# A change to a kernel

A Trainium2 kernel in Tile. Each change is traced through the code before it is run; then its result is given, and at the end why.

## The inputs

From the reference program:

~~~python
kernel_name = 'mk_hybrid_d1_jaxref_r4_ea9ce1'
~~~

The reference program's inputs, by name, type and shape:

~~~text
L0_attn_a_x: float32 [4, 1024, 512]
L0_attn_a_in_proj_w: float32 [2192, 512]
L0_attn_a_conv_w: float32 [1152, 4]
L0_attn_a_conv_b: float32 [1152]
L0_attn_a_dt_bias: float32 [16]
L0_attn_a_A_log: float32 [16]
L0_attn_a_D: float32 [16]
L0_attn_a_norm_w: float32 [1024]
L0_attn_a_out_proj_w: float32 [512, 1024]
L0_attn_b_in_proj_w: float32 [512, 2368]
L0_attn_b_conv_w: float32 [1280, 4]
L0_attn_b_conv_b: float32 [1280]
L0_attn_b_A_log: float32 [64]
L0_attn_b_D: float32 [64]
L0_attn_b_dt_bias: float32 [64]
L0_attn_b_norm_w: float32 [1024]
L0_attn_b_out_proj_w: float32 [1024, 512]
L0_ffn_in_gamma: float32 [512]
L0_ffn_in_beta: float32 [512]
L0_ffn_agg_w: float32 [512, 512]
L0_ffn_agg_b: float32 [512]
L0_ffn_pn_gamma: float32 [512]
L0_ffn_pn_beta: float32 [512]
L0_ffn_d1_w: float32 [512, 2048]
L0_ffn_d1_b: float32 [2048]
L0_ffn_d2_w: float32 [2048, 512]
L0_ffn_d2_b: float32 [512]
L0_ffn_bc_w: float32 [512, 512]
L0_ffn_bc_b: float32 [512]
L0_ffn_gate_w: float32 [512, 512]
L0_ffn_gate_b: float32 [512]
L0_ffn_out_gamma: float32 [512]
L0_ffn_out_beta: float32 [512]
~~~

## The kernel

This version passes the check below. Parts that the changes do not touch are left out, as marked.

~~~python
from contextlib import ExitStack
import concourse.bass as bass
import concourse.tile as tile
from concourse import mybir
from concourse.masks import make_identity
from concourse._compat import with_exitstack
F32 = mybir.dt.float32
BF16 = mybir.dt.bfloat16
F16 = mybir.dt.float16
AF = mybir.ActivationFunctionType
ALU = mybir.AluOpType
PSUM = bass.MemoryType.PSUM
P = 128
GC = 2
GT = GC * P
D = 512
KD = D // P
E = 1024
KE = E // P
FF = 2048
KF = FF // P
TAPS = 4
HIST = TAPS - 1
A_MIN = -200.0
A_SCALE = 2.0**-40
A_LOG_MAX = 88.0
A_ROUND = 1.5 * 2.0**15
LO_SCALE = 2.0**10
LOG_TERMS = [0.24393907, 0.21398561, 0.28620207, 0.3999871, 0.6666668, 2.0]
MASKED = -(2.0**15)
class Mixer:
    def __init__(self, name, heads, state, c_at, mup_z, mup_conv, eps, norm_after_gate):
        self.name = name
        self.heads = heads
        self.head = E // heads
        self.state = state
# ... lines 37 to 41 left out
        self.tiles = self.conv // P
# ... lines 43 to 46 left out
        self.cols = self.dt0 + heads
        self.c_tile, self.c_part = c_at
MIX_A = Mixer("a", 16, 64, (KE, 64), 1.0, 1.0, 1e-6, True)
MIX_B = Mixer("b", 64, 128, (KE + 1, 0), 0.25, 0.5, 1e-5, False)
# ... lines 51 to 88 left out
):
    nc = tc.nc
    NB, S, _ = x.shape
    NCH = S // P
    NT = NB * NCH
    const = ctx.enter_context(tc.tile_pool(name="const", bufs=1))
    xp = ctx.enter_context(tc.tile_pool(name="xp", bufs=6, reuse_waits="tile"))
    dr = ctx.enter_context(tc.tile_pool(name="dr", bufs=1, space=bass.MemoryType.DRAM))
    wts = ctx.enter_context(tc.tile_pool(name="wts", bufs=1))
    pp = ctx.enter_context(tc.tile_pool(name="pp", bufs=2, reuse_waits="tile"))
# ... lines 99 to 101 left out
    for part in ("a", "f", "b"):
        streams.append([dr.tile([P, D], F32, tag=f"x{part}{i}", name=f"x{part}{i}") for i in range(NT)])
    streams.append([out_rows[i] for i in range(NT)])
    def load_x(src, i, name):
        t = xp.tile([P, D], F32, tag="x", name=name)
        nc.sync.dma_start(t, src[i])
        return t
    def load_big(tag, shape, src, name, parts):
        t = wts.tile(shape, F32, tag=tag, name=name)
        v = src.rearrange("(k p) n -> p k n", p=P)
        for i, (k0, k1, n0, n1) in enumerate(parts):
            eng = nc.sync if i % 2 == 0 else nc.gpsimd
            eng.dma_start(t[:, k0:k1, n0:n1], v[:, k0:k1, n0:n1])
        return t
    first_x = [load_x(x_rows, i, f"x_first{i}") for i in range(GC)]
    ident = const.tile([P, P], F32, tag="ident", name="ident")
    make_identity(nc, ident)
    ones = const.tile([P, P], F32, tag="ones", name="ones")
    nc.vector.memset(ones, 1.0)
    le = const.tile([P, P], F32, tag="le", name="le")
# ... lines 122 to 124 left out
    gt = const.tile([P, P], F32, tag="gt", name="gt")
# ... lines 126 to 128 left out
    later = const.tile([P, P], BF16, tag="later", name="later")
    nc.vector.tensor_scalar(later, le, 1.0, -MASKED, ALU.subtract, ALU.mult)
    ident16 = const.tile([P, P], BF16, tag="ident16", name="ident16")
    nc.vector.tensor_copy(ident16, ident)
    neg_half = const.tile([P, 1], F32, tag="neg_half", name="neg_half")
    nc.vector.memset(neg_half, -0.5)
    cols = const.tile([P, 4 * KD + KF], F32, tag="cols", name="cols")
    ing, inb, png, pnb = (cols[:, n * KD : (n + 1) * KD] for n in range(4))
    d1b = cols[:, 4 * KD :]
    gam, bet = (pp.tile([P, D], F32, tag=tag, name=tag, bufs=1) for tag in ("gam", "bet"))
    def rsqrt(v):
        nc.gpsimd.tensor_tensor(v, v, neg_half[: v.shape[0]], ALU.pow)
    def layer_stats(pool, src, eps, tag, name, out=None):
        n = src.shape[0]
        st = pool.tile([P, 6], F32, tag=f"st_{tag}", name=f"st_{name}")
        nc.vector.bn_stats(st[:n], src)
        mv = pool.tile([P, 2], F32, tag=f"mv_{tag}", name=f"mv_{name}") if out is None else out
        nc.vector.bn_aggr(mv[:n], st[:n])
        nc.vector.tensor_scalar_add(mv[:n, 1:2], mv[:n, 1:2], eps)
        rsqrt(mv[:n, 1:2])
        return mv[:n]
    def normalize(dst, src, mv):
        nc.vector.tensor_scalar(dst, src, mv[:, 0:1], mv[:, 1:2], ALU.subtract, ALU.mult)
    def load_shared():
        for t, v in ((ing, in_gamma), (inb, in_beta), (png, pn_gamma), (pnb, pn_beta), (d1b, d1_b)):
            nc.gpsimd.dma_start(t, v)
        for t, v in ((gam, out_gamma), (bet, out_beta)):
            nc.gpsimd.dma_start(t, v.partition_broadcast(P))
    def mixer(m, in_w, conv_w, conv_b, dt_bias, A_log, Dv, norm_w, out_w, src, dst, first, stats, last_steps={}):
        NH, HD, N = m.heads, m.head, m.state
        HB = 4
        HT = P // HD
        HALF = NH // 2
        CT = max(HD, 32)
        CG = P // CT
        HC = CT // HD
        HW = 2 * HC - 1
        TS = NH // 16
        HP = max(NH, 32)
        LB = 4
        SH = P // N
        SW = E // SH
        NE = 2 * NH + NH // SH
        def state_at(half):
            return (slice(half * N, half * N + N), slice(0, 512)) if SH == 2 else (slice(0, N), slice(half * 512, half * 512 + 512))
        stack = ExitStack()
        with stack:
            wk = stack.enter_context(tc.tile_pool(name=f"wk_{m.name}", bufs=1, reuse_waits="tile"))
            sm = stack.enter_context(tc.tile_pool(name=f"sm_{m.name}", bufs=2, reuse_waits="tile"))
            p_mm = stack.enter_context(tc.tile_pool(name=f"mm_{m.name}", bufs=7, space=PSUM))
            p_y = stack.enter_context(tc.tile_pool(name=f"y_{m.name}", bufs=1, space=PSUM))
            dram = stack.enter_context(tc.tile_pool(name=f"cs_{m.name}", bufs=2, space=bass.MemoryType.DRAM))
            def mm(name):
                return p_mm.tile([P, 512], F32, tag="mm", name=name)
            cuts = [(m.z0, 256), (m.bc0, m.cols), (m.h0, m.h0 + 512), (m.h0 + 512, m.bc0), (256, m.h0)]
            w_in = load_big(
                "w1", [P, KD, m.cols], in_w, f"w_in_{m.name}", [(0, KD, n0, n1) for n0, n1 in cuts]
            )
            q = nc.scalar if first else nc.sync
            Ab = wk.tile([P, NH], F32, tag="Ab", name=f"Ab_{m.name}")
            q.dma_start(Ab, A_log.partition_broadcast(P))
            cw = wk.tile([P, m.tiles, TAPS], F32, tag="cw", name=f"cw_{m.name}")
            q.dma_start(cw, conv_w)
            cb = wk.tile([P, m.tiles], F32, tag="cb", name=f"cb_{m.name}")
            q.dma_start(cb, conv_b)
            dtb = wk.tile([P, NH], F32, tag="dtb", name=f"dtb_{m.name}")
            q.dma_start(dtb, dt_bias.partition_broadcast(P))
            nw = wk.tile([P, KE], F32, tag="nw", name=f"nw_{m.name}")
            nc.sync.dma_start(nw, norm_w)
            Dc = wk.tile([P, KE], F32, tag="Dc", name=f"Dc_{m.name}")
# ... lines 199 to 213 left out
            hdts = [
                wk.tile([P, NH // HC, HW, HD], F32, tag=f"hdt{i}", name=f"hdt_{m.name}_{i}") for i in range(2)
# ... lines 216 to 220 left out
            flags = wk.tile([P, 2 * HB + 3], F32, tag="flags", name=f"flags_{m.name}")
# ... lines 222 to 235 left out
            for i in range(2):
                past = wk.tile([P, TS, P], F16, tag=f"past{i}", name=f"past_{m.name}_{i}")
# ... lines 238 to 241 left out
                upto = wk.tile([P, TS, HB, P], F16, tag=f"upto{i}", name=f"upto_{m.name}_{i}")
# ... lines 243 to 254 left out
            sign = wk.tile([P, 1], F32, tag="sign", name=f"sign_{m.name}")
# ... lines 256 to 259 left out
            def catch_up():
                while later_on:
                    later_on.pop(0)()
            small = []
            def large(*args, **kw):
                nc.tensor.matmul(*args, **kw)
                if small:
                    small.pop(0)()
            def finish(part):
                while any(p is part for p, _ in pending):
                    small.pop(0)()
            pending = []
            def defer(part, steps, first=False):
                runs = []
                for n, step in enumerate(steps):
                    last = n == len(steps) - 1
                    if last:
                        pending.append((part, None))
                    def run(step=step, last=last):
                        step()
                        if last:
                            pending[:] = [p for p in pending if p[0] is not part]
                    runs.append(run)
                small[:] = runs + small if first else small + runs
            class Group:
                def __init__(self, b, g):
                    self.b, self.g = b, g
                    self.tag = f"{m.name}_{b}_{g}"
                    self.xs = []
                    self.early = {}
                    for c in range(GC):
                        i = b * NCH + g * GC + c
                        self.xs.append(first[i] if i < len(first) else load_x(src, i, f"x_{self.tag}_{c}"))
                    tiles = [b * NCH + g * GC + c for c in range(GC)]
                    self.steps = [last_steps[i](i, x) for i, x in zip(tiles, self.xs) if i in last_steps]
            def norm(f, prev):
                tag = f.tag
                mv = sm.tile([P, GC, 3], F32, tag="mv_x", name=f"mv_{tag}")
                def measure(c):
                    st = sm.tile([P, 6], F32, tag="st_x", name=f"st_{tag}_{c}")
                    nc.vector.bn_stats(st, f.xs[c])
                    nc.vector.bn_aggr(mv[:, c, 0:2], st)
                    nc.vector.tensor_scalar_add(mv[:, c, 1:2], mv[:, c, 1:2], 1e-5)
                    rsqrt(mv[:, c, 1:2])
# ... lines 304 to 317 left out
                for c in range(GC):
                    nc.vector.scalar_tensor_tensor(mv[:, c, 2:3], mv[:, c, 0:1], -1.0, mv[:, c, 1:2], ALU.mult, ALU.mult)
                    xn = wk.tile([P, D], F32, tag="xn", name=f"xn_{tag}_{c}", bufs=2)
# ... lines 321 to 326 left out
                xnT = f.xnT = wk.tile([P, KD, HIST + GT], F32, tag="xnT", name=f"xnT_{tag}", bufs=3)
# ... lines 328 to 331 left out
                def turn(c, k, tps={}):
                    if k == 0:
                        tps[c] = mm(f"tpx_{tag}_{c}")
                    nc.tensor.transpose(tps[c][:, k * P : (k + 1) * P], xns[c][:, k * P : (k + 1) * P], ident)
                    if k == KD - 1:
                        nc.scalar.copy(
                            xnT[:, :, HIST + c * P : HIST + (c + 1) * P], tps[c].rearrange("p (k t) -> p k t", k=KD)
                        )
                defer(xnT, [lambda c=c, k=k: turn(c, k) for c in range(GC) for k in range(KD)])
                yield
            def front(f, behind):
# ... lines 343 to 345 left out
                f.Bc = wk.tile([N, GT], F32, tag="Bc", name=f"Bc_{tag}", bufs=2)
                f.Cc = wk.tile([P, GT], F32, tag="Cc", name=f"Cc_{tag}", bufs=2)
                f.hs = []
                us = {}
                def convolve(j):
# ... lines 351 to 359 left out
                    u = us[j] = wk.tile([P, GT], F32, tag="u", name=f"u_{tag}_{j}", bufs=3)
# ... lines 361 to 367 left out
                def silu(j):
                    u = us.pop(j)
                    th = wk.tile([P, GT], F32, tag="th", name=f"th_{tag}_{j}", bufs=2)
# ... lines 371 to 381 left out
                    if j % 2 == 0:
                        f.hs.append(wk.tile([P, 2, GT], F32, tag="h", name=f"h_{tag}_{j}", bufs=8))
                    nc.vector.scalar_tensor_tensor(f.hs[-1][:, j % 2, :], th, 1.0, u, ALU.add, ALU.mult)
                v = sm.tile([P, GC, NH], F32, tag="v", name=f"v_{tag}", bufs=1)
                pds = []
                def project_dt(c, k):
                    if k == 0:
                        pds.append(mm(f"pd_{tag}_{c}"))
                    nc.tensor.matmul(
                        pds[c][:, :NH],
                        xnT[:, k, HIST + c * P : HIST + (c + 1) * P],
                        w_in[:, k, m.dt0 : m.dt0 + NH],
                        start=(k == 0),
                        stop=(k == KD - 1),
                    )
                    if k == KD - 1:
                        nc.vector.tensor_add(v[:, c, :], pds[c][:, :NH], dtb)
# ... lines 399 to 401 left out
                def gate(n):
# ... lines 403 to 415 left out
                    if q == 1:
                        tz = wk.tile([P, 512], F32, tag="t2k", name=f"tz_{tag}_{rr}", bufs=4)
                        nc.scalar.activation(tz, pz, AF.Tanh, scale=gc)
                        later_on.append(lambda: gated(pz, tz))
                def gated(pz, tz):
                    z = wk.tile([P, 2, GT], F32, tag="z", name=f"z_{tag}_{len(f.zs)}", bufs=7)
                    nc.vector.scalar_tensor_tensor(z.rearrange("p e t -> p (e t)"), tz, 1.0, pz, ALU.add, ALU.mult)
                    f.zs.append(z)
                def softplus():
                    finish(v)
                    dt = f.dt = sm.tile([P, GC, NH], F32, tag="dt", name=f"dt_{tag}")
# ... lines 427 to 429 left out
                    exu = wk.tile([P, 512], F32, tag="t2k", name=f"exu_{tag}", bufs=4)
# ... lines 431 to 446 left out
                    a = f.a = sm.tile([P, GC, NH], F32, tag="a", name=f"a_{tag}")
                    nc.vector.tensor_mul(a, dt, Ab.unsqueeze(1).to_broadcast([P, GC, NH]))
                    nc.vector.tensor_scalar(a, a, A_MIN * A_SCALE, 1.0 / A_SCALE, ALU.max, ALU.mult)
                    parts = wk.tile([P, 512], F32, tag="t2k", name=f"parts_{tag}", bufs=4)
# ... lines 451 to 459 left out
                    for c in range(GC):
                        nc.tensor.matmul(
                            pcs[: 2 * HP, c * P : (c + 1) * P],
                            parts[:, c, :, :].rearrange("p i h -> p (i h)"),
                            le,
                            start=True,
                            stop=True,
                        )
                    rows = slice(0, 2 * HP)
                    ncs = wk.tile([P, 512], F32, tag="t2k", name=f"ncs_{tag}", bufs=4)
                    two = wk.tile([P, 2, GT], F16, tag="two", name=f"two_{tag}")
                    nc.scalar.activation(ncs[rows, :GT], pcs[rows, :GT], AF.Identity, scale=sign[rows])
                    nc.scalar.activation(two[rows, 0], pcs[rows, :GT], AF.Identity, scale=sign[rows])
                    nc.vector.tensor_sub(two[rows, 1], ncs[rows, :GT], two[rows, 0])
                    f.cs = dram.tile([GC, 2 * HP // 4, 2, 4, P], F16, tag="cs", name=f"csd_{tag}")
                    for c in range(GC):
                        for j in range(2):
                            nc.sync.dma_start(f.cs[c, :, j], two[rows, j, c * P : (c + 1) * P])
                    yield
                order = [*range(KE, m.tiles), *range(KE)]
                steps = [("gate", n) for n in range(2)] + [("conv", n) for n in range(3)]
                steps += [("gate", n) for n in (2, 3)] + [("conv", n) for n in range(3, len(order))]
                steps += [("gate", n) for n in range(4, 8)]
                more = norm(behind, f if behind.b == f.b else None) if behind is not None else iter(())
                soft = softplus()
                for at, (kind, n) in enumerate(steps):
# ... lines 486 to 500 left out
                yield 0.0
            def heads_of(ap):
                return ap.rearrange("p (h d) -> p h d", d=HD)
            def over_head(ap, parts, n):
                return ap.unsqueeze(2).to_broadcast([parts, n, HD])
            def packed(t, n):
                return t[:, n, 0::2, :]
            def lay_sums(f, c):
                k = f.b * NCH + f.g * GC + c
                past, upto = pasts[k % 2], sums[k % 2]
                upto = upto.rearrange("(r w) t h l -> r w t h l", w=32)
                for i in range(2):
                    rows = f.cs[c, i * HP // 4 : (i * HP + NH) // 4].rearrange("(t r) j h l -> t r j h l", r=4)
                    for j in range(2):
                        nc.sync.dma_start(upto[:, 10 * i + j], rows[:, :, j].rearrange("t r h l -> r t h l"))
                    for r in range(4):
                        p0 = 32 * r + 10 * i + 2
                        nc.sync.dma_start(past[p0 : p0 + 2 * HB], rows[:, r].rearrange("t j h l -> (j h) t l"))
            state = {"S": None, "tail": iter(())}
            def tail(f, c, sqs):
                i = f.b * NCH + f.g * GC + c
                tag = f"{m.name}_{i}"
                cols = slice(c * P, (c + 1) * P)
                pout = mm(f"pout_{tag}")
                ssq = mm(f"ssq_{tag}")
                for e in range(KE):
                    on = dict(start=(e == 0), stop=(e == KE - 1))
                    nc.tensor.matmul(pout, f.hs[e // 2][:, e % 2, cols], w_out[:, e, :], **on)
                    if e >= KE - 2:
                        nc.tensor.matmul(
                            ssq[:, 0:1], sqs[0][:, e - KE + 2, :], ones[:, 0:1], start=(e == KE - 2), stop=(e == KE - 1)
                        )
                po = wk.tile([P, D], F32, tag="t2k", name=f"out_{tag}", bufs=4)
                rs = sm.tile([P, 1], F32, tag="rs", name=f"rs_{tag}", bufs=1)
                def leave():
                    nc.scalar.copy(po, pout)
                    nc.vector.tensor_scalar(rs, ssq[:, 0:1], 1.0 / E, m.eps, ALU.mult, ALU.add)
                    rsqrt(rs)
                later_on.append(leave)
                yield
                nc.vector.tensor_scalar_mul(rs, rs, gc)
                nc.vector.scalar_tensor_tensor(f.xs[c], po, rs, f.xs[c], ALU.mult, ALU.add)
                later_on.append(lambda: nc.scalar.dma_start(dst[i], f.xs[c]))
                layer_stats(sm, f.xs[c], 1e-5, "g", f"g{tag}", out=stats[:, i, 0:2])
                later_on.append(
                    lambda: nc.vector.scalar_tensor_tensor(
                        stats[:, i, 2:3], stats[:, i, 0:1], -1.0, stats[:, i, 1:2], ALU.mult, ALU.mult
                    )
                )
                yield
            def prologue(f, c):
                i = f.b * NCH + f.g * GC + c
                tag = f"{m.name}_{i}"
                cols = slice(c * P, (c + 1) * P)
                hdt = hdts[i % 2]
                got = {}
                def turn(half, q):
                    if q == 0:
                        got["tp"] = mm(f"tph_{tag}_{half}")
                    tp = got["tp"]
                    nc.tensor.transpose(tp[:, q * P : (q + 1) * P], f.hs[half * 2 + q // 2][:, q % 2, cols], ident)
                    if q < 3:
                        return
                    n = slice(half * HALF // HC, (half + 1) * HALF // HC)
                    nc.vector.tensor_mul(
                        packed(hdt, n),
                        tp.rearrange("p (n u d) -> p n u d", u=HC, d=HD),
                        f.dt[:, c, half * HALF : (half + 1) * HALF]
                        .rearrange("p (n u) -> p n u", u=HC)
                        .unsqueeze(3)
                        .to_broadcast([P, HALF // HC, HC, HD]),
                    )
                    later_on.append(lambda: skip(half))
                def skip(half):
                    for e in range(4 * half, 4 * half + 4):
                        h = f.hs[e // 2][:, e % 2, cols]
                        nc.scalar.activation(h, h, AF.Identity, scale=Dc[:, e : e + 1])
                def sums_of(q):
                    if q == 0:
                        got["misc"] = mm(f"misc_{tag}")
                    misc = got["misc"]
                    if q == 0:
                        nc.tensor.matmul(misc[:, :P], f.Bc[:, cols], f.Cc[:N, cols], start=True, stop=True)
                    elif q < 3:
                        nc.tensor.matmul(
                            misc[:, P + (q - 1) * NH : P + q * NH], (le, gt)[q - 1], f.a[:, c, :], start=True, stop=True
                        )
                    elif q == 3:
                        for i in range(SH):
                            nc.tensor.matmul(
                                misc[i * N : i * N + N, P + 2 * NH : P + NE],
                                ones[:, :N],
                                f.a[:, c, i * NH // SH : (i + 1) * NH // SH],
                                start=True,
                                stop=True,
                                skip_group_check=True,
                            )
                    else:
                        nc.tensor.transpose(misc[:, P + NE : P + NE + N], f.Bc[:, cols], ident[:N, :N])
                        Gm = wk.tile([P, P], F32, tag="Gm", name=f"Gm_{tag}", bufs=2)
                        nc.vector.tensor_mul(Gm, misc[:, :P], le)
                        ea = sm.tile([P, NE], F32, tag="ea", name=f"ea_{tag}", bufs=2)
                        nc.scalar.activation(ea, misc[:, P : P + NE], AF.Exp)
                        Bt = wk.tile([P, N], F32, tag="Bt", name=f"Bt_{tag}", bufs=2)
                        nc.scalar.copy(Bt, misc[:, P + NE : P + NE + N])
                        f.early[c] = Gm, ea, Bt
                return [lambda q=q: sums_of(q) for q in range(5)] + [
                    lambda half=half, q=q: turn(half, q) for half in range(2) for q in range(4)
                ]
            def chunk(f, c, following):
                ci = f.g * GC + c
                i = f.b * NCH + ci
                tag = f"{m.name}_{i}"
                cols = slice(c * P, (c + 1) * P)
                begin, end = ci == 0, ci == NCH - 1
                hs, zs, a, Bc, Cc = f.hs, f.zs, f.a, f.Bc, f.Cc
                past, upto = pasts[i % 2], sums[i % 2]
                last = state["tail"]
                hdt = hdts[i % 2]
                finish(f)
                Gm, ea, Bt = f.early[c]
                el, er, et = ea[:, :NH], ea[:, NH : 2 * NH], ea[:, 2 * NH :]
                if c + 1 < GC:
                    defer(f, prologue(f, c + 1))
                def decays(t):
                    sg = [mm(f"seg_{tag}_{t}_{r}").rearrange("p (h l) -> p h l", h=HB) for r in range(4)]
                    for r in range(4):
                        for q in range(2):
                            at = slice(64 * q, 64 * q + 64)
                            nc.tensor.matmul(
                                sg[r][at, :, at],
                                ident16[at, at],
                                later[at, at].unsqueeze(1).to_broadcast([64, HB, 64]),
                                start=True,
                                stop=False,
                                skip_group_check=True,
                            )
                    for r in range(4):
                        rows = slice(32 * r, 32 * r + 21)
                        nc.tensor.matmul(
                            sg[r], past[rows, t, :], upto[rows, t], start=False, stop=True, skip_group_check=True
                        )
                    Ls = []
                    for r0 in (0, 2):
                        L = wk.tile([P, 2, HB, P], F32, tag="L", name=f"L_{tag}_{t}_{r0}", bufs=LB)
                        for r in range(2):
                            nc.scalar.activation(L[:, r], sg[r0 + r], AF.Exp)
                        Ls.append(L)
                    return Ls
                def weigh(Ls):
                    for L in Ls:
                        Lr = L.rearrange("p r h l -> p (r h) l")
                        nc.vector.tensor_mul(Lr, Lr, Gm.unsqueeze(1).to_broadcast([P, 2 * HB, P]))
                def inner(t, Ls, half, py, started):
                    for n in range(2 * HB):
                        if CG == 4:
                            u, cg = divmod(n, CG)
                            e, r, hq = 2 * t + half, cg // 2, cg % 2 * 2 + u
                        else:
                            r, hq = divmod(n, HB)
                            e, cg, u = 4 * half + 2 * r + hq // 2, hq % 2, 0
                        h = e * HT + cg * HC + u
                        nc.tensor.matmul(
                            py[cg * CT : (cg + 1) * CT, e % 4, :],
                            hdt[:, h // HC, u : u + HC, :],
                            Ls[half][:, r, hq, :],
                            start=not started[cg],
                            stop=False,
                            skip_group_check=True,
                        )
                        started[cg] = True
                tmps = []
                def from_state():
                    pos = []
                    for half in range(2):
                        rows, hsl = state_at(half)
                        po = mm(f"po_{tag}_{half}")
                        nc.tensor.matmul(po, Cc[rows, cols], state["S"][rows, hsl], start=True, stop=True)
                        pos.append(po)
                    for half, po in enumerate(pos):
                        tmp = wk.tile([P, 512], F32, tag="yo", name=f"yo_{tag}_{half}", bufs=2)
                        nc.vector.tensor_mul(
                            heads_of(tmp), heads_of(po), over_head(el[:, half * HALF : (half + 1) * HALF], P, HALF)
                        )
                        tmps.append(tmp)
                def open_y(half):
                    py = p_y.tile([P, 4, P], F32, tag="y", name=f"py_{tag}_{half}")
                    if not begin:
                        for q in range(4):
                            nc.tensor.matmul(
                                py[:, q, :],
                                tmps[half][:, q * P : (q + 1) * P],
                                ident,
                                start=(q == 0),
                                stop=False,
                                is_transpose=True,
                                skip_group_check=True,
                            )
                    return py, [not begin] * CG
                sqs = []
                def close_y(half, py):
                    sq = wk.tile([P, 4, P], F32, tag="sq", name=f"sq_{tag}_{half}", bufs=2)
                    for r in range(2):
                        yh = hs[half * 2 + r][:, :, cols]
                        nc.vector.tensor_add(yh, py[:, 2 * r : 2 * r + 2, :], yh)
                        sr = sq[:, 2 * r : 2 * r + 2, :]
                        if not m.norm_after_gate:
                            nc.scalar.activation(sr, yh, AF.Square)
                        nc.gpsimd.tensor_mul(yh, yh, zs[half * 2 + r][:, :, cols])
                        if m.norm_after_gate:
                            later_on.append(
                                lambda sr=sr, yh=yh: nc.scalar.activation(sr, yh, AF.Square, scale=gc)
                            )
                    sqs.append(sq)
                def to_state():
                    if end:
                        state["S"] = None
                        return
                    for q in range(2 // SH):
                        pst = mm(f"pst_{tag}_{q}")
                        for half in range(q, q + SH):
                            rows, hsl = state_at(half)
                            nc.tensor.matmul(
                                pst[rows],
                                Bt,
                                hdr[:, half * 512 : half * 512 + 512],
                                start=True,
                                stop=True,
                                skip_group_check=True,
                            )
                        if begin:
                            nc.vector.tensor_copy(Sp[:, hsl], pst)
                        else:
                            nc.vector.tensor_add(Sp[:, hsl], Sp[:, hsl], pst)
                    state["S"] = Sp
                state.pop("fold", lambda: None)()
# ... lines 737 to 740 left out
                if not end:
                    hdr = wk.tile([P, E], F32, tag="hdr", name=f"hdr_{tag}")
                    nc.gpsimd.tensor_mul(
                        hdr.rearrange("p (n u d) -> p n u d", u=HC, d=HD),
                        packed(hdt, slice(0, NH // HC)),
                        er.rearrange("p (n u) -> p n u", u=HC).unsqueeze(3).to_broadcast([P, NH // HC, HC, HD]),
                    )
                    if begin:
                        Sp = wk.tile([P, SW], F32, tag="S", name=f"S_{tag}")
                    else:
                        Sp = state["S"]
                        nc.gpsimd.tensor_mul(heads_of(Sp), heads_of(Sp), over_head(et, P, NH // SH))
                yield 2.0
                weigh(L0)
                if CG == 4:
                    L1 = decays(1)
                    next(last, None)
                    yield 2.2
                    weigh(L1)
                    py, on = open_y(0)
                    for half in range(2):
                        inner(0, L0, half, py, on)
# ... lines 763 to 777 left out
                    for half in range(2):
                        inner(3, L3, half, py, on)
                    close_y(1, py)
                else:
                    next(last, None)
# ... lines 783 to 785 left out
                    for half in range(2):
                        py, on = open_y(half)
                        inner(0, L0, half, py, on)
                        close_y(half, py)
                        yield 3.8
                if following is not None:
                    lay_sums(*following)
                def fold():
                    nc.vector.tensor_add(sqs[0], sqs[0], sqs[1])
                    nc.vector.tensor_add(sqs[0][:, :2], sqs[0][:, :2], sqs[0][:, 2:])
# ... lines 796 to 837 left out
    def ffn(r, src, dst, stats, filling, bias_on_pe):
        CG = P // 32
        KQ = KF // CG
        leaves = r == 0
        stack = ExitStack()
        with stack:
            wk = stack.enter_context(tc.tile_pool(name=f"wk_f{r}", bufs=1, reuse_waits="tile"))
            sm = stack.enter_context(tc.tile_pool(name=f"sm_f{r}", bufs=4, reuse_waits="tile"))
            p_tp = stack.enter_context(tc.tile_pool(name=f"tp_f{r}", bufs=2, space=PSUM))
            p_g = stack.enter_context(tc.tile_pool(name=f"g_f{r}", bufs=2, space=PSUM))
            p_t = stack.enter_context(tc.tile_pool(name=f"t_f{r}", bufs=2, space=PSUM))
            p_c = stack.enter_context(tc.tile_pool(name=f"c_f{r}", bufs=2, space=PSUM))
            def load_tile(i, name):
                t = wk.tile([P, D], F32, tag="x", name=name, bufs=10)
                nc.sync.dma_start(t, src[i])
                return t
            def row(src, tag, parts=P):
                t = wk.tile([parts, D], F32, tag=tag, name=f"{tag}_{r}")
                nc.gpsimd.dma_start(t, src.partition_broadcast(parts))
                return t
            gw = wk.tile([P, KD, D], F32, tag="gw", name=f"gw_{r}")
# ... lines 859 to 861 left out
            w_d1 = wts.tile([P, KD, FF], F32, tag="w1", name=f"d1_{r}")
            xl = wk.tile([NB, D], F32, tag="row", name=f"xl_{r}")
            w_agg = wk.tile([P, KD, D], F32, tag="aggbc", name=f"agg_{r}")
            d2_rows = d2_w.rearrange("(s r) n -> s r n", s=2)
            w_d2 = [wts.tile([P, KE, D], F32, tag="w2", name=f"d2a_{r}")]
            w_d2.append(wk.tile([P, KE, D], F32, tag="d2b_w", name=f"d2b_w_{r}"))
            v_d1 = d1_w.rearrange("(k p) n -> p k n", p=P)
            ahead = {}
            with tc.manual_schedule(engines={mybir.EngineType.SP}):
# ... lines 871 to 879 left out
                for w, v in zip(w_d2, d2_rows):
                    nc.sync.dma_start(w, v.rearrange("(k p) n -> p k n", p=P))
            def spread(ap):
                return ap.unsqueeze(2).to_broadcast([P, ap.shape[1], NB])
            def zero_columns(tag, n):
                t = wk.tile([P, n, 32], F32, tag=tag, name=f"{tag}_{r}")
                nc.gpsimd.memset(t, 0.0)
                return t
            tnT = zero_columns("tnT", KD)
            hT = zero_columns("hT", KF)
            sums = wk.tile([P, NB], F32, tag="sums", name=f"sums_{r}")
# ... lines 891 to 893 left out
            def to_columns(src, n, name):
                tp = p_c.tile([P, 512], F32, tag="c", name=name)
                for k in range(n):
                    nc.tensor.transpose(
                        tp[:, k * NB : (k + 1) * NB], src[:, k * P : (k + 1) * P], ident[:NB, :NB]
                    )
                return tp[:, : n * NB].rearrange("p (k b) -> p k b", k=n)
            def bank(name):
                return p_t.tile([P, D], F32, tag="t", name=name)
            def split_project(src, weight, name):
# ... lines 904 to 915 left out
                rows = wk.tile([P, D], F32, tag="rows", name=f"rows_{name}", bufs=2)
# ... lines 917 to 925 left out
            th = wk.tile([NB, D], F32, tag="thought", name=f"thought_{r}")
# ... lines 927 to 929 left out
            for s in range(4):
                tag = f"{r}_{s}"
                tn = wk.tile([NB, D], F32, tag="row", name=f"tn_{tag}")
# ... lines 933 to 945 left out
                hr = wk.tile([P, D], F32, tag="rows", name=f"hr_{tag}", bufs=2)
                nc.scalar.copy(hr, ps)
                tp = p_c.tile([P, 512], F32, tag="c", name=f"tph_{tag}")
# ... lines 949 to 959 left out
            def normed(i, xi, name):
                xn = wk.tile([P, D], F32, tag="xn", name=name, bufs=6)
                nc.scalar.activation(xn, xi, AF.Identity, bias=stats[:, i, 2:3], scale=stats[:, i, 1:2])
                return xn
            def turn_tile(i, xn):
                tag = f"{r}_{i}"
                tp = p_tp.tile([P, 512], F32, tag="tp", name=f"tpg_{tag}")
                for k in range(KD):
                    nc.tensor.transpose(tp[:, k * P : (k + 1) * P], xn[:, k * P : (k + 1) * P], ident)
                xnT = wk.tile([P, KD, P], F32, tag="xnT", name=f"xnT_f{tag}", bufs=2)
                nc.scalar.copy(xnT.rearrange("p k t -> p (k t)"), tp)
                return xnT
            def project_gate(i, xnT):
                tag = f"{r}_{i}"
                ps = p_g.tile([P, 512], F32, tag="g", name=f"g_ps_{tag}")
                for k in range(KD):
                    nc.tensor.matmul(ps, xnT[:, k, :], gw[:, k, :], start=(k == 0), stop=(k == KD - 1 and not bias_on_pe))
                if bias_on_pe:
                    nc.tensor.matmul(ps, ones[0:1, :], gb[0:1, :], start=False, stop=True)
                return ps
            kept = {}
            for i in filling:
# ... lines 982 to 984 left out
                if leaves:
                    nc.vector.tensor_add(ps, ps, gb)
                    sg = wk.tile([P, D], F32, tag="sg", name=f"sg_{tag}", bufs=4)
                    nc.scalar.activation(sg, ps, AF.Tanh, scale=0.5)
                    kept[i] = dr.tile([P, D], F32, tag=f"sg{i}", name=f"sgd_{tag}")
                    nc.sync.dma_start(kept[i], sg)
                else:
                    kept[i] = wk.tile([P, D], F32, tag="kept", name=f"kept_{tag}", bufs=len(filling))
                    nc.vector.tensor_copy(kept[i], ps)
            w_bc = wk.tile([P, KD, D], F32, tag="aggbc", name=f"bc_{r}")
            nc.sync.dma_start(w_bc, bc_w.rearrange("(k p) n -> p k n", p=P))
            nc.vector.tensor_scalar_mul(bcb, bcb, 0.5)
            thT = wk.tile([P, KD, NB], F32, tag="thT", name=f"thT_{r}")
# ... lines 998 to 1001 left out
            hb = wk.tile([NB, D], F32, tag="row", name=f"hb_{r}")
            nc.vector.scalar_tensor_tensor(hb, ps[:NB], 0.5, bcb, ALU.mult, ALU.add)
            hbd = dr.tile([NB, D], F32, tag="hb", name=f"hbd_{r}")
            nc.sync.dma_start(hbd, hb)
            hbc = {}
            def halves(b):
                if b not in hbc:
                    pool, n = (pp, 2) if leaves else (wk, NB)
                    hbc[b] = pool.tile([P, D], F32, tag="hbc", name=f"hbc_{r}_{b}", bufs=n)
                    nc.sync.dma_start(hbc[b], hbd[b].partition_broadcast(P))
                return hbc[b]
            class Tile:
                def __init__(self, i, resumed):
                    self.i, self.resumed = i, resumed
                    self.tag = f"{r}_{i}"
                    self.x = load_tile(i, f"x_{'g' if resumed else 'f'}{self.tag}")
                def normalize(self):
                    self.xn = normed(self.i, self.x, f"xn_{'g' if self.resumed else 'f'}{self.tag}")
                def turn(self):
                    if not self.resumed:
                        self.xnT = turn_tile(self.i, self.xn)
                def project(self):
                    if not self.resumed:
                        self.th = project_gate(self.i, self.xnT)
                def add_bias(self):
                    if not self.resumed and not bias_on_pe:
                        nc.vector.tensor_add(self.th, self.th, gb)
                def tanh(self):
                    if self.resumed:
                        self.th = p_c.tile([P, D], F32, tag="c", name=f"th_{self.tag}")
                        nc.scalar.activation(self.th, kept[self.i], AF.Tanh, scale=0.5)
                    else:
                        nc.scalar.activation(self.th, self.th, AF.Tanh, scale=0.5)
                def weigh(self):
                    self.sg = wk.tile([P, D], F32, tag="sg", name=f"sc_{self.tag}", bufs=4)
                    nc.vector.scalar_tensor_tensor(
                        self.sg, self.th, 1.0, halves(self.i // NCH), ALU.add, ALU.mult
                    )
                def add(self):
                    nc.gpsimd.tensor_add(self.sg, self.xn, self.sg)
                def add_beta(self):
                    nc.gpsimd.tensor_add(self.x, self.x, bet)
                def measure(self):
                    self.mo = sm.tile([P, 3], F32, tag="mo", name=f"mo_{self.tag}")
                    layer_stats(sm, self.sg, 1e-6, "o", f"o{self.tag}", out=self.mo[:, 0:2])
                def shift(self):
                    mo = self.mo
                    nc.vector.scalar_tensor_tensor(mo[:, 2:3], mo[:, 0:1], -1.0, mo[:, 1:2], ALU.mult, ALU.mult)
                def scale(self):
                    self.no = bank(f"no_{self.tag}")
                    nc.scalar.activation(
                        self.no, self.sg, AF.Identity, bias=self.mo[:, 2:3], scale=self.mo[:, 1:2]
                    )
                def leave(self):
                    nc.vector.tensor_mul(self.no, self.no, gam)
                    nc.vector.tensor_add(self.x, self.no, self.x)
                    nc.sync.dma_start(dst[self.i], self.x)
# ... lines 1059 to 1094 left out
            def last_step(i, xi):
                tag = f"{r}_{i}"
                hb_i = halves(i // NCH)
                sg = pp.tile([P, D], F32, tag="sgl", name=f"sgl_{tag}")
                nc.sync.dma_start(sg, kept[i])
                def steps():
                    nc.vector.scalar_tensor_tensor(sg, sg, 1.0, hb_i, ALU.add, ALU.mult)
                    o = pp.tile([P, D], F32, tag="o", name=f"o_{tag}", bufs=1)
# ... lines 1103 to 1114 left out
    stats = [pp.tile([P, NT, 3], F32, tag="stats", name=f"stats_{r}") for r in range(2)]
# ... lines 1116 to 1121 left out
def _columns(v):
    return v.reshape(-1, P).T
def _taps(w):
    return w.reshape(-1, P, TAPS).transpose(1, 0, 2)
_A, _B, _F = "L0_attn_a_", "L0_attn_b_", "L0_ffn_"
_INS = [
# ... lines 1128 to 1161 left out
def kernel(**inputs):
# ... lines 1163 to 1167 left out
    for name, lay in _INS:
# ... lines 1169 to 1171 left out
        args.append(nc.dram_tensor(f"in_{name}", a.shape, mybir.dt.from_np(a.dtype), kind="ExternalInput").ap())
    shape = inputs[_A + "x"].shape
    args.append(nc.dram_tensor("out_0", shape, F32, kind="ExternalOutput").ap())
# ... lines 1175 to 1179 left out
~~~

## The check

Each version is built for the chip and then run in the instruction-level simulator with its race detector on. The run must end, and the outputs must be finite and agree with the reference within bounds. A version can fail by a data race, a semaphore race, a deadlock, NaN or inf, wrong values, a read of memory that it has not written, or a refusal by the build. The simulator fills memory that was never written with NaN and refuses most reads of bytes that still belong to an earlier tile. Tile gives a tile its slot at its first write; tiles of one tag take their slots in the order in which the code first writes them, while other ready work may be reordered; a deadlock over slots is found when the kernel is built.

## Change 1, to the kernel above

~~~diff
--- before.py
+++ after.py
@@ -168,15 +168,16 @@
         LB = 4
         SH = P // N
         SW = E // SH
-        NE = 2 * NH + NH // SH
-        def state_at(half):
-            return (slice(half * N, half * N + N), slice(0, 512)) if SH == 2 else (slice(0, N), slice(half * 512, half * 512 + 512))
+        NL = NH if SH == 1 else 0
+        NE = NL + NH + NH // SH
+        def of_half(i, n):
+            return slice(i * n // SH, (i + 1) * n // SH)
         stack = ExitStack()
         with stack:
             wk = stack.enter_context(tc.tile_pool(name=f"wk_{m.name}", bufs=1, reuse_waits="tile"))
             sm = stack.enter_context(tc.tile_pool(name=f"sm_{m.name}", bufs=2, reuse_waits="tile"))
-            p_mm = stack.enter_context(tc.tile_pool(name=f"mm_{m.name}", bufs=7, space=PSUM))
-            p_y = stack.enter_context(tc.tile_pool(name=f"y_{m.name}", bufs=1, space=PSUM))
+            p_mm = stack.enter_context(tc.tile_pool(name=f"mm_{m.name}", bufs=8 - SH, space=PSUM))
+            p_y = stack.enter_context(tc.tile_pool(name=f"y_{m.name}", bufs=SH, space=PSUM))
             dram = stack.enter_context(tc.tile_pool(name=f"cs_{m.name}", bufs=2, space=bass.MemoryType.DRAM))
             def mm(name):
                 return p_mm.tile([P, 512], F32, tag="mm", name=name)
@@ -287,6 +288,7 @@
                     self.tag = f"{m.name}_{b}_{g}"
                     self.xs = []
                     self.early = {}
+                    self.els_at = {}
                     for c in range(GC):
                         i = b * NCH + g * GC + c
                         self.xs.append(first[i] if i < len(first) else load_x(src, i, f"x_{self.tag}_{c}"))
@@ -471,6 +473,15 @@
                     nc.scalar.activation(ncs[rows, :GT], pcs[rows, :GT], AF.Identity, scale=sign[rows])
                     nc.scalar.activation(two[rows, 0], pcs[rows, :GT], AF.Identity, scale=sign[rows])
                     nc.vector.tensor_sub(two[rows, 1], ncs[rows, :GT], two[rows, 0])
+                    if SH == 2:
+                        pel = mm(f"pel_{tag}")
+                        for c in range(GC):
+                            nc.tensor.matmul(pel[:NH, c * P : (c + 1) * P], a[:, c, :], le, start=True, stop=True)
+                        elh = wk.tile([NH, GT], F32, tag="elh", name=f"elh_{tag}")
+                        nc.scalar.activation(elh, pel[:NH, :GT], AF.Exp)
+                        f.els = dram.tile([GC, NH, P], F32, tag="els", name=f"els_{tag}")
+                        for c in range(GC):
+                            nc.sync.dma_start(f.els[c], elh[:, c * P : (c + 1) * P])
                     f.cs = dram.tile([GC, 2 * HP // 4, 2, 4, P], F16, tag="cs", name=f"csd_{tag}")
                     for c in range(GC):
                         for j in range(2):
@@ -516,6 +527,11 @@
                     for r in range(4):
                         p0 = 32 * r + 10 * i + 2
                         nc.sync.dma_start(past[p0 : p0 + 2 * HB], rows[:, r].rearrange("t j h l -> (j h) t l"))
+                if SH == 2 and f.g * GC + c > 0:
+                    el = f.els_at[c] = wk.tile([P, NH // 2, P], F32, tag="elb", name=f"elb_{m.name}_{k}", bufs=2)
+                    for i in range(SH):
+                        rows = f.els[c][of_half(i, NH)]
+                        nc.sync.dma_start(el[i * N : i * N + N], rows.unsqueeze(0).to_broadcast([N, NH // SH, P]))
             state = {"S": None, "tail": iter(())}
             def tail(f, c, sqs):
                 i = f.b * NCH + f.g * GC + c
@@ -581,16 +597,17 @@
                     misc = got["misc"]
                     if q == 0:
                         nc.tensor.matmul(misc[:, :P], f.Bc[:, cols], f.Cc[:N, cols], start=True, stop=True)
-                    elif q < 3:
-                        nc.tensor.matmul(
-                            misc[:, P + (q - 1) * NH : P + q * NH], (le, gt)[q - 1], f.a[:, c, :], start=True, stop=True
-                        )
+                    elif q == 1:
+                        if NL:
+                            nc.tensor.matmul(misc[:, P : P + NL], le, f.a[:, c, :], start=True, stop=True)
+                    elif q == 2:
+                        nc.tensor.matmul(misc[:, P + NL : P + NL + NH], gt, f.a[:, c, :], start=True, stop=True)
                     elif q == 3:
                         for i in range(SH):
                             nc.tensor.matmul(
-                                misc[i * N : i * N + N, P + 2 * NH : P + NE],
+                                misc[i * N : i * N + N, P + NL + NH : P + NE],
                                 ones[:, :N],
-                                f.a[:, c, i * NH // SH : (i + 1) * NH // SH],
+                                f.a[:, c, of_half(i, NH)],
                                 start=True,
                                 stop=True,
                                 skip_group_check=True,
@@ -619,7 +636,7 @@
                 hdt = hdts[i % 2]
                 finish(f)
                 Gm, ea, Bt = f.early[c]
-                el, er, et = ea[:, :NH], ea[:, NH : 2 * NH], ea[:, 2 * NH :]
+                el, er, et = ea[:, :NL], ea[:, NL : NL + NH], ea[:, NL + NH :]
                 if c + 1 < GC:
                     defer(f, prologue(f, c + 1))
                 def decays(t):
@@ -671,11 +688,18 @@
                         started[cg] = True
                 tmps = []
                 def from_state():
+                    if SH == 2:
+                        Cs = wk.tile([P, NH // 2, P], F32, tag="Cs", name=f"Cs_{tag}")
+                        spread = Cc[:, cols].unsqueeze(1).to_broadcast([P, NH // 2, P])
+                        nc.vector.tensor_mul(Cs, f.els_at[c], spread)
+                        tmps[:] = [Cs, state["S"]]
+                        return
                     pos = []
                     for half in range(2):
-                        rows, hsl = state_at(half)
                         po = mm(f"po_{tag}_{half}")
-                        nc.tensor.matmul(po, Cc[rows, cols], state["S"][rows, hsl], start=True, stop=True)
+                        nc.tensor.matmul(
+                            po, Cc[:, cols], state["S"][:, half * 512 : half * 512 + 512], start=True, stop=True
+                        )
                         pos.append(po)
                     for half, po in enumerate(pos):
                         tmp = wk.tile([P, 512], F32, tag="yo", name=f"yo_{tag}_{half}", bufs=2)
@@ -683,6 +707,23 @@
                             heads_of(tmp), heads_of(po), over_head(el[:, half * HALF : (half + 1) * HALF], P, HALF)
                         )
                         tmps.append(tmp)
+                def open_both():
+                    ys = [(p_y.tile([P, 4, P], F32, tag="y", name=f"py_{tag}_{i}"), [False] * CG) for i in range(SH)]
+                    for q in range(0 if begin else 4):
+                        for i, cg in ((0, 0), (1, 1), (0, 1), (1, 0)):
+                            py, on = ys[i]
+                            j = q * HT + cg
+                            rows = slice(i * N, i * N + N)
+                            nc.tensor.matmul(
+                                py[cg * CT : (cg + 1) * CT, q, :],
+                                tmps[1][rows, j * HD : (j + 1) * HD],
+                                tmps[0][rows, j, :],
+                                start=not on[cg],
+                                stop=False,
+                                skip_group_check=True,
+                            )
+                            on[cg] = True
+                    return ys
                 def open_y(half):
                     py = p_y.tile([P, 4, P], F32, tag="y", name=f"py_{tag}_{half}")
                     if not begin:
@@ -718,12 +759,12 @@
                         return
                     for q in range(2 // SH):
                         pst = mm(f"pst_{tag}_{q}")
-                        for half in range(q, q + SH):
-                            rows, hsl = state_at(half)
+                        hsl = slice(q * 512, q * 512 + 512)
+                        for i in range(SH):
                             nc.tensor.matmul(
-                                pst[rows],
+                                pst[i * N : i * N + N],
                                 Bt,
-                                hdr[:, half * 512 : half * 512 + 512],
+                                hdr[:, of_half(i, E) if SH == 2 else hsl],
                                 start=True,
                                 stop=True,
                                 skip_group_check=True,
@@ -745,11 +786,11 @@
                         packed(hdt, slice(0, NH // HC)),
                         er.rearrange("p (n u) -> p n u", u=HC).unsqueeze(3).to_broadcast([P, NH // HC, HC, HD]),
                     )
-                    if begin:
-                        Sp = wk.tile([P, SW], F32, tag="S", name=f"S_{tag}")
-                    else:
-                        Sp = state["S"]
-                        nc.gpsimd.tensor_mul(heads_of(Sp), heads_of(Sp), over_head(et, P, NH // SH))
+                    Sp = state["S"]
+                    if begin or SH == 2:
+                        Sp = wk.tile([P, SW], F32, tag="S", name=f"S_{tag}", bufs=SH)
+                    if not begin:
+                        nc.gpsimd.tensor_mul(heads_of(Sp), heads_of(state["S"]), over_head(et, P, NH // SH))
                 yield 2.0
                 weigh(L0)
                 if CG == 4:
@@ -783,8 +824,8 @@
                     yield 2.5
                     to_state()
                     yield 2.0
-                    for half in range(2):
-                        py, on = open_y(half)
+                    ys = open_both()
+                    for half, (py, on) in enumerate(ys):
                         inner(0, L0, half, py, on)
                         close_y(half, py)
                         yield 3.8
~~~

### Trace

1. Hunks in order.
- `NL`, `NE`, `of_half` replace `state_at`; `p_mm` gets `8 - SH` banks, `p_y` gets `SH`.
- `els_at` dict on Group.
- `softplus`, SH==2: PSUM `pel`, SBUF `elh` [16,256], DRAM `f.els`.
- `lay_sums`: tag "elb" [128,8,128], bufs=2, broadcast DMAs from `f.els`.
- `sums_of`: new column offsets in `misc`; the `le` matmul only if `NL`.
- `el, er, et` slices of `ea`.
- `from_state`, SH==2: `Cs = els * C`, `tmps = [Cs, S]`.
- `open_both`: two "y" tiles, 16 matmuls.
- `to_state`: same slices, rewritten.
- `Sp` is a fresh tile per chunk for SH==2, tag "S" bufs=SH.
- The else branch calls `open_both`.

2. Constants. Mixer a: NH=16, HD=64, N=64, SH=2, HT=2, CT=64, CG=2, HC=1, NL=0, NE=24, SW=512; it takes the else branch. Mixer b: NH=64, HD=16, N=128, SH=1, CG=4, NL=64, NE=192; it takes the `CG == 4` branch. For b: banks 7+1 as before, `misc` offsets P, P+64, P+128 as before, `of_half(0,64)` is 0:64, `Cc[:, cols]` equals rows 0:128, `hsl` is q*512, `Sp` is allocated only at `begin` with bufs=1. Mixer b emits the same instructions.

3. `misc` for a. Columns 0:128 G, 128:144 `gt` sums, 144:152 totals, 152:216 transpose. `ea` reads 128:152, all written by q=2 and q=3 (both partition halves). `misc` is allocated at q==0; q==1 emits nothing but still runs as a deferred step. `el = ea[:, :0]` is an empty slice that no instruction uses; the Trainium skill does not say whether an empty slice is refused. `er` = 0:16, `et` = 16:24 match the writes.

4. `pel`. `a[:, c, :]` is [128 tokens, 16] stationary, `le` moving, output [16,128] at partition 0. This is the cumulative sum per head, in the orientation of the `pcs` matmul above it, and the transpose of the old `le`-stationary form. Two `start=True` matmuls share a bank, but each is a whole group; clearing bits keeps the data, so `pel[:16, :256]` is fully written before the Exp. `f.els[c]` [16,128] matches `elh[:, c*128:(c+1)*128]`. "els" is a DRAM tile like "cs", and is read in the same `lay_sums`.

5. `elb`. Who writes `f.els_at[c]` before `from_state` reads it? `lay_sums(*following)` at the end of the previous chunk, under `f.g*GC + c > 0`, which is `not begin`. The call of `from_state` and the first `lay_sums` lie in lines left out (737–740, 796–837). The old body read `state["S"]`, which is None at `begin`, so the call is guarded. Partitions 0:64 get heads 0–7, partitions 64:128 heads 8–15, each a contiguous 8×128 fp32 run; the source repeats, the destination does not. All 128 partitions are written. Slot for chunk k+1 needs the release of chunk k−1's tile, read by an earlier vector mul: no cycle.

6. `Cs`. Both SBUF inputs start at partition 0, so no quadrant split. `Cc[64:128]` must hold C: the old `Cc[rows, cols]` read rows 64:128 for half 1, and `c_at=(KE, 64)`; the writer is left out. `Cs` has one slot; chunk k+1's write waits for chunk k's `open_both` matmuls, whose inputs come from earlier vector work (`Cs`, the `tensor_add` into the previous `Sp`). Those precede it on VectorE.

7. `open_both` values. q=0: j=0 and 1; q=3: j=6 and 7. Stationary `S[rows, j*64:(j+1)*64]` is [64 n, 64 d], up to column 512; moving `Cs[rows, j, :]` is [64 n, 128 tokens]; both start at partition i*64. Output `py[cg*64:+64, q, :]`. Head = 8i+j. In `inner`: r,hq = divmod(n,4), e = 4·half+2r+hq//2, cg = hq%2, h = 2e+cg, column e%4. With q = e%4, h = 8·half + 2q + cg = 8i+j. The layouts agree.

8. Accumulation bits. Per bank, cg=0 covers quadrants 0–1 and cg=1 quadrants 2–3. At q=0 each (i,cg) gets `start=True`, clearing only its own quadrants; q=1..3 overwrite on clear bits in disjoint columns; `inner` then adds, since `on` is [True, True]. At `begin`, `range(0)` emits nothing, `on` is [False, False], and `inner` starts each cg, as `[not begin]*CG` did.

9. Row tiles and banks. The Trainium skill's "PSUM — Partial Sum Buffer" states that different row tiles may not write the same bank at once. Row tile 0 (partitions 0:64) writes only `ys[0]`, row tile 64 only `ys[1]`; they are two live tiles in two banks. Does `inner` collide? It contracts over all 128 partitions and follows directly: the last `open_both` matmul is (1,0), rows 64:128 into `ys[1]`, and the next is `inner` half 0 into `ys[0]`. The last write to `ys[0]` is (0,1) from row tile 0, two matmuls back, into quadrants 2–3, column q=3; `inner` n=0 writes quadrants 0–1 and n=1 quadrants 2–3, from a full-height tile that occupies rows 0:64 too, so it shares array rows with that write. For `ys[1]`, eight `inner` matmuls lie between. Matmuls start and end in program order per "TensorE: Matmul & The Clock Gate". This remains the most exposed place, without a shown conflict.

10. Old versus new state. `tmps[1]` captures `state["S"]` at `from_state`; `to_state` runs before `open_both` and rebinds `state["S"]`. With SH==2, `Sp` is a new tile: gpsimd writes `Sp` from old S, vector adds `pst` into `Sp`, and the old S stays intact for `open_both`. Slots: chunk k writes S_k while S_{k−1} lives; chunk k+1 needs S_{k−1} released, whose last readers are chunk k's `open_both`. Two slots suffice. At `end`, `Sp` is not allocated and `tmps[1]` still holds the tile. At the next `begin`, the copy takes a slot freed earlier. `to_state`: `pst[0:64]`, `pst[64:128]` from `hdr` 0:512 and 512:1024, `hsl` 0:512, as before.

11. PSUM slots for a: six "mm" instead of seven. The two `po` tiles and their reads are gone; `pel` is added and read at once by ScalarE. Long holders: `decays` 4, `pout`+`ssq` until `leave`, `pz` until `gated`, deferred `tp`/`misc`/`tps`/`pd`. A deadlock needs seven tiles whose release follows the seventh's write. `leave` and `gated` wait in `later_on`; the interleaving with `catch_up` is left out (486–500, 737–740, 783–785, 796–837). `pout`, `ssq` and one `pz` plus four `sg` would make seven, but each `sg` is released only after both matmul loops, so that overlap would block. The printed lines show no such overlap. "y": both previous tiles are released by `close_y` adds in the previous chunk.

12. SBUF for a, per partition: +8192 elb, +4096 Cs, +1024 elh, +2048 S, −4096 "yo", −64 ea: about +11 KiB. The total cannot be formed. Mixer b, unchanged, has larger `hdt` (2×32×3×16×4 = 12 KiB against 8), four times the `past`/`upto` size and twice the S, so a has room below b's peak.

13. Weighing. No certain fault was found. Possible ones, in order: a slot deadlock with six "mm" banks in unseen interleaving, SBUF space or the empty `el` slice at build, a bank conflict around `open_both`. The riskiest new access is the row-tiled write in `open_both`, closed by `py, on = ys[i]` giving each row tile its own bank; the stale-state hazard is closed by `if begin or SH == 2` with `bufs=SH`. The forecast is a pass.

Verdict before the run: it passes the check (chance of passing: 70 in 100).

### Result

The version passed the check. It also gave the right result on a Trainium2 chip.

## Why change 1 passed

A near version failed with a data race:

~~~text
PsumBankConflict: PSUM bank conflict (core 0): PE WRITE(py_a_1_0_1035) and the earlier PE WRITE(py_a_1_0_1035) both use PSUM bank 7, partitions 64-95, and nothing orders them: the earlier instruction is PE instruction #274 and engine PE is only synchronized with PE instructions through #254. PSUM collision: two Tensor Engine matmuls from different row tiles (stationary operands at SBUF partitions 64 and 0, tiling mode 64x64) write the same PSUM bank quadrant (partitions 64-127 and 64-127) without ordering. The PE array runs different row tiles of one tiling mode concurrently; on trn2 this is NRT error 1004 (PSUM_COLLISION) at 4 or more fp32 columns per matmul and silently wrong sums at 1-2 c [cut]
~~~

From that version to this one (the hunks that bear on the fault; 3 others are left out):

~~~diff
--- before.py
+++ after.py
@@ -171,13 +171,12 @@
         NL = NH if SH == 1 else 0
         NE = NL + NH + NH // SH
-        def of_half(ap, i):
-            w = ap.shape[-1] // KE
-            return ap.rearrange("p (q i w) -> p i q w", i=SH, w=w)[:, i]
+        def of_half(i, n):
+            return slice(i * n // SH, (i + 1) * n // SH)
         stack = ExitStack()
         with stack:
             wk = stack.enter_context(tc.tile_pool(name=f"wk_{m.name}", bufs=1, reuse_waits="tile"))
             sm = stack.enter_context(tc.tile_pool(name=f"sm_{m.name}", bufs=2, reuse_waits="tile"))
-            p_mm = stack.enter_context(tc.tile_pool(name=f"mm_{m.name}", bufs=7, space=PSUM))
-            p_y = stack.enter_context(tc.tile_pool(name=f"y_{m.name}", bufs=1, space=PSUM))
+            p_mm = stack.enter_context(tc.tile_pool(name=f"mm_{m.name}", bufs=8 - SH, space=PSUM))
+            p_y = stack.enter_context(tc.tile_pool(name=f"y_{m.name}", bufs=SH, space=PSUM))
             dram = stack.enter_context(tc.tile_pool(name=f"cs_{m.name}", bufs=2, space=bass.MemoryType.DRAM))
             def mm(name):
@@ -712,22 +708,23 @@
                         )
                         tmps.append(tmp)
+                def open_both():
+                    ys = [(p_y.tile([P, 4, P], F32, tag="y", name=f"py_{tag}_{i}"), [False] * CG) for i in range(SH)]
+                    for q in range(0 if begin else 4):
+                        for i, cg in ((0, 0), (1, 1), (0, 1), (1, 0)):
+                            py, on = ys[i]
+                            j = q * HT + cg
+                            rows = slice(i * N, i * N + N)
+                            nc.tensor.matmul(
+                                py[cg * CT : (cg + 1) * CT, q, :],
+                                tmps[1][rows, j * HD : (j + 1) * HD],
+                                tmps[0][rows, j, :],
+                                start=not on[cg],
+                                stop=False,
+                                skip_group_check=True,
+                            )
+                            on[cg] = True
+                    return ys
                 def open_y(half):
                     py = p_y.tile([P, 4, P], F32, tag="y", name=f"py_{tag}_{half}")
-                    if SH == 2 and not begin:
-                        Cs, S = tmps
-                        on = [False] * CG
-                        for q in range(2):
-                            for i, cg in ((0, 0), (1, 1), (0, 1), (1, 0)):
-                                j = (2 * half + q) * HT + cg
-                                nc.tensor.matmul(
-                                    py[cg * CT : (cg + 1) * CT, 2 * q + i, :],
-                                    S[i * N : i * N + N, j * HD : (j + 1) * HD],
-                                    Cs[i * N : i * N + N, j, :],
-                                    start=not on[cg],
-                                    stop=False,
-                                    skip_group_check=True,
-                                )
-                                on[cg] = True
-                        return py, on
                     if not begin:
                         for q in range(4):
@@ -828,6 +825,6 @@
                     to_state()
                     yield 2.0
-                    for half in range(2):
-                        py, on = open_y(half)
+                    ys = open_both()
+                    for half, (py, on) in enumerate(ys):
                         inner(0, L0, half, py, on)
                         close_y(half, py)
~~~

The weak place is `open_both`. For mixer a (N=64) its matmuls take the stationary operand `tmps[1][rows, ...]` from partitions 0:64 or 64:128, so two row tiles of one tiling mode can run at once. The Trainium skill's "PSUM — Partial Sum Buffer" states that two TensorE writes from different row tiles into one bank and quadrant collide, and the message agrees.

The line `py, on = ys[i]` keeps this right: `i` picks both the rows and the PSUM tile. `p_y` with `bufs=SH` holds two live banks, paid for by `8 - SH` = 6 "mm" banks. Each bank gets `open_both` writes from one row tile only. The slices of `of_half` put heads 0–7 and 8–15 in separate state halves, so row half and output half coincide.

The near version had one `py` (`bufs=1`) and wrote `py[cg * CT : (cg + 1) * CT, 2 * q + i, :]`. The two row tiles differed only in columns. The message names `py_a_1_0_1035`, the first chunk with a state, partitions 64-127 and stationary partitions 64 and 0. The pair is likely `(1, 1)` and `(0, 1)`, adjacent in the loop, both with cg=1. The message cites error 1004 for trn2; no chip run of that version is shown.

The trace in hindsight. Step 9 decided it: each row tile writes only its own `ys[i]` bank, the separation that the near version lacked. Step 10 closed the old-state hazard. One false count, in step 12: "−64 ea" covers one slot; `ea` drops from 40 to 24 columns with `bufs=2`, so −128 bytes, which leaves the total near +11 KiB. Steps 5, 6 and 11 rested on left-out lines: the guard on `from_state`, the writer of `Cc[64:128]`, and the `catch_up` interleaving. The pass settles the six-bank deadlock doubt, the SBUF space and the empty `el` slice, and the race detector raised nothing where `inner` follows `open_both`.

To carry over. When a change adds matmuls whose operands start at different SBUF partitions (row tiles), check that no two row tiles of one tiling mode write the same PSUM bank and quadrant unordered. Different columns of one tile do not separate them; a separate live PSUM tile per row tile does.
